# A change to a kernel

A Trainium2 kernel in Tile. Each change is traced through the code before it is run; then its result is given, and at the end why.

## The inputs

From the reference program:

~~~python
kernel_name = 'mk_cond_seq_d4_seqx_r8_4514a8'
~~~

The reference program's inputs, by name, type and shape:

~~~text
x: float32 [32, 128, 144]
cond_1152: float32 [32, 144]
L0_cond_w_mod: float32 [144, 864]
L0_cond_b_mod: float32 [864]
L0_cond_w_qkv: float32 [144, 432]
L0_cond_b_qkv: float32 [432]
L0_cond_g_q: float32 [9]
L0_cond_g_k: float32 [9]
L0_cond_w_proj: float32 [144, 144]
L0_cond_b_proj: float32 [144]
L0_cond_w1: float32 [144, 576]
L0_cond_b1: float32 [576]
L0_cond_w2: float32 [576, 144]
L0_cond_b2: float32 [144]
L1_cond_P: float32 [144, 64]
L1_cond_W: float32 [2016, 144]
L1_cond_b: float32 [2016]
L2_cond_W_qkv: float32 [144, 432]
L2_cond_b_qkv: float32 [432]
L2_cond_W_proj: float32 [144, 144]
L2_cond_b_proj: float32 [144]
L2_cond_W_fc1: float32 [144, 576]
L2_cond_b_fc1: float32 [576]
L2_cond_W_fc2: float32 [576, 144]
L2_cond_b_fc2: float32 [144]
L2_cond_W_ada: float32 [144, 864]
L2_cond_b_ada: float32 [864]
L3_cond_w_adaln: float32 [144, 864]
L3_cond_b_adaln: float32 [864]
L3_cond_w_qkv: float32 [144, 432]
L3_cond_b_qkv: float32 [432]
L3_cond_w_proj: float32 [144, 144]
L3_cond_b_proj: float32 [144]
L3_cond_w_gate: float32 [144, 4]
L3_cond_w1: float32 [4, 144, 576]
L3_cond_b1: float32 [4, 576]
L3_cond_w2: float32 [4, 576, 144]
L3_cond_b2: float32 [4, 144]
~~~

## The kernel

This version passes the check below. Parts that the changes do not touch are left out, as marked.

~~~python
from collections import defaultdict
from contextlib import ExitStack
import concourse.bass as bass
import concourse.tile as tile
from concourse import mybir
from concourse._compat import with_exitstack
F32 = mybir.dt.float32
U32 = mybir.dt.uint32
I32 = mybir.dt.int32
AF = mybir.ActivationFunctionType
ALU = mybir.AluOpType
AX = mybir.AxisListType
PSUM = bass.MemoryType.PSUM
DRAM = bass.MemoryType.DRAM
B, T, C = 32, 128, 144
KH = C // 2
CM, CR = 128, 16
NH, HD = 16, 9
FF = 4 * C
NFC = 5
SHARED = 8
NPC = 9
MLP_COLS = NFC * (128 + 128 + C)
PAIR_COLS = NPC * (256 + C)
D = 64
E = 4
G = 4
NG = B // G
EPS = 1e-6
SCALE = HD**-0.5
THETA = 2.0
NSQ = 18
NSQ1 = 4
KP = 80
NB2 = B // 2
SH_A, SH_M, SC_A, SC_M = range(4)
MODC = 4 * (CM + 32)
SLOT = 16
ONE = HD
RSQRT = 0x5F3759DF
TINY = 1e-18
ROWS = (0, 2, 1, 3)
K_ID, K_MASK, K_TRI, K_SU, K_I2, K_LEV = 0, 128, 130, 194, 338, 482
K_THR = K_LEV + 6 * D
K_WTS = K_THR + 2 * NSQ
K_ONES = K_WTS + 2 * NSQ
K_END = K_ONES + D
@with_exitstack
def tile_kernel(ctx: ExitStack, tc: tile.TileContext, a: dict, out: bass.AP):
    nc = tc.nc
    ctx.enter_context(tc.manual_schedule())
    const = ctx.enter_context(tc.tile_pool(name="const", bufs=1))
    small = ctx.enter_context(tc.tile_pool(name="small", bufs=4))
    work = ctx.enter_context(tc.tile_pool(name="work", bufs=2))
    dram = ctx.enter_context(tc.tile_pool(name="dram", bufs=1, space=DRAM))
    ps_o = ctx.enter_context(tc.tile_pool(name="ps_o", bufs=1, space=PSUM))
    ps_m = ctx.enter_context(tc.tile_pool(name="ps_m", bufs=7, space=PSUM))
    def bank(shape, name):
        n = 1
        for s in shape[1:]:
            n *= s
        t = ps_m.tile([128, 512], F32, tag="m", name=name)
        v = t[: shape[0], :n]
        if len(shape) == 3:
            v = v.rearrange("p (a b) -> p a b", b=shape[2])
        elif len(shape) == 4:
            v = v.rearrange("p (a b c) -> p a b c", b=shape[2], c=shape[3])
        return v
    cst = const.tile([128, K_END], F32, name="cst")
    ident = cst[:, K_ID : K_ID + 128]
    rmask = cst[:, K_MASK : K_MASK + 2]
    x_sb = const.tile([128, B, C], F32, name="x_sb")
    def load_x(g):
        nc.sync.dma_start(
            x_sb[:, g * G : (g + 1) * G, :],
            a["x"][g * G : (g + 1) * G].rearrange("b t c -> t b c"),
        )
    def load(pool, name, q=None):
        t = pool.tile(list(a[name].shape), F32, name=name)
        (q or nc.sync).dma_start(t, a[name])
        return t
    mlps = const.tile([128, MLP_COLS + 2048], F32, name="mlps")
    hid = const.tile([128, NPC, G, T], F32, name="hid")
    prep = ExitStack()
    pp = prep.enter_context(tc.tile_pool(name="prep", bufs=1))
    pq = prep.enter_context(tc.tile_pool(name="prep_qr", bufs=1))
    pe = prep.enter_context(tc.tile_pool(name="prep_expm", bufs=1))
    def mat(name, tag=None):
        tag = tag or name
        if tag in ("pow1", "pow2"):
            at0 = MLP_COLS + 1024 * (tag == "pow2")
            return mlps[:, at0 : at0 + 1024].rearrange("p (b d) -> p b d", d=D)
        if tag in ("hi", "even_lo"):
            at0 = 4 + 2 * (tag == "hi")
            t = hid[:, at0 : at0 + 2].rearrange("p a i t -> p (a i t)")
            return t.rearrange("p (b d) -> p b d", d=D)
        return pe.tile([128, NB2, D], F32, tag=tag, name=name)
    def load_wmod(l, tags):
        w = []
        for k, tag in enumerate(tags):
            t = mat(f"{l}_wmod{k}", tag).rearrange("p b d -> p (b d)")[:KP, : MODC + 2 * C]
            nc.sync.dma_start(t, a[f"{l}_wmod"][:, k, :])
            w.append(t)
        return w
    cond = pp.tile([B, C], F32, name="cond")
    at = pp.tile([128, C + 1], F32, name="at")
# ... lines 107 to 112 left out
    gqk = const.tile([128, 2], F32, name="gqk")
# ... lines 114 to 118 left out
    def load_attn(pool, l, q=None):
        p = Block()
        for k in ("wqk", "wqkR", "wv", "wvR", "wproj"):
            setattr(p, k, load(pool, f"{l}_{k}", q))
        return p
    def views(t, n1, n2):
        p = Block()
        p.w1, p.w1R = t[:, : n1 * 128], t[:, n1 * 128 : n1 * 256]
        p.w2 = t[:, n1 * 256 : n1 * 256 + n2 * C].rearrange("p (m c) -> p m c", c=C)
        return p
    def load_mlp(l, at0):
        t = mlps[:, at0 : at0 + MLP_COLS]
        nc.sync.dma_start(t, a[f"{l}_mlp"])
        MLPS.append(views(t, NFC, NFC))
    MLPS = []
# ... lines 134 to 138 left out
    NI = 8
    w4s = []
    def load_W4(c):
        wt = mat(f"wt{c}", ("pow3", "pow4", "even_lo", "odd_lo")[c % 4])[:KP]
        wt = wt.rearrange("p (k i) d -> p k i d", k=2)
        nc.sync.dma_start(wt, a["W4"][:, :, c * NI : (c + 1) * NI, :])
        w4s.append(wt)
# ... lines 146 to 149 left out
    neghalf = const.tile([128, 8], F32, name="neghalf")
    nc.vector.memset(neghalf, -0.5)
    half = const.tile([128, 1], F32, name="half")
    nc.vector.memset(half, 0.5)
    before = const.tile([128, E, E], F32, name="before")
# ... lines 155 to 159 left out
    def ring(shape, name, n, fill):
        bufs = []
        for i in range(n):
            t = const.tile(shape, F32, name=f"{name}{i}")
            fill(t)
            bufs.append(t)
        state = {"i": 0}
        def take():
            state["i"] += 1
            return bufs[(state["i"] - 1) % n]
        return take
    def zeros(t):
        nc.gpsimd.memset(t, 0.0)
    def fill_v(t):
        nc.gpsimd.memset(t, 0.0)
        tv = t.rearrange("p (q r) s -> p q r s", r=2)
        for r in range(2):
            nc.gpsimd.memset(tv[:, :, r, r * SLOT + ONE : r * SLOT + ONE + 1], 1.0)
    def fill_qk(t):
        nc.gpsimd.memset(t, 0.0)
        for i in range(2):
            nc.gpsimd.memset(t[:, 16 + 8 * i : 24 + 8 * i, ONE + i : ONE + i + 1], 1.0)
    nc.gpsimd.memset(hid[:, SHARED], 0.0)
    nc.gpsimd.memset(hid[64:65, SHARED], 1.0)
    take_xr = ring([128, 128], "xr", 7, zeros)
    take_nm = ring([128, 128], "nm", 2, zeros)
    take_qk = ring([128, 32, SLOT], "qkn", 2, fill_qk)
    take_v = ring([128, 2 * NH, 32], "vaug", 2, fill_v)
    cs = pp.tile([B, 2, KH + 1], F32, name="cs")
    nc.vector.memset(cs[:, :, KH : KH + 1], 1.0)
    nc.scalar.activation(cs[:, :, :KH], cond.rearrange("b (k p) -> b k p", p=KH), AF.Silu)
    csT = pp.tile([KH + 1, 2, B], F32, name="csT")
    pst = bank([KH + 1, 2, B], "ps_cs")
    for k in range(2):
        nc.tensor.transpose(pst[:, k, :], cs[:, k, :], ident[:B, :B])
    nc.vector.tensor_copy(csT, pst)
    def rows4(i):
        return slice(32 * i, 32 * i + 32)
    gates = dram.tile([3, 2, B * C], F32, name="gates")
    modM, modR = [], []
    def modulations(n):
        w = w_mods[n]
        mm = const.tile([128, 4, B], F32, name=f"modM{n}")
        mr = const.tile([128, 4, B], F32, name=f"modR{n}")
# ... lines 204 to 220 left out
    def layer_gates(n):
# ... lines 222 to 230 left out
        gsb = pp.tile([B, 2 * C], F32, tag="gsb", name=f"gsb{n}")
# ... lines 232 to 236 left out
    def load_gates(layer, g, n):
        t = work.tile([128, G, C], F32, tag=f"gates{n}", name=f"gates_{layer}_{g}_{n}")
        nc.sync.dma_start(
            t.rearrange("p b c -> p (b c)"),
            gates[layer, n, g * G * C : (g + 1) * G * C].partition_broadcast(128),
        )
        return t
    uT = const.tile([128, C], F32, name="uT")
    uM = const.tile([128, D], F32, name="uM")
    uR = const.tile([128, D], F32, name="uR")
    rotU = const.tile([128, NB2, C], F32, name="rotU")
    qr_rest = 3 * D
    def prep_qr():
        u0 = pq.tile([128, D], F32, name="u0")
        ssa = pq.tile([128, D], F32, name="ssa")
        rca = pq.tile([128, D], F32, name="rca")
        tau = pq.tile([128, D], F32, name="tau")
        tri = cst[:, K_TRI : K_TRI + D]
        for j in range(D):
# ... lines 256 to 260 left out
            row = small.tile([128, C + 1], F32, tag="qrr", name=f"qrr{j}", bufs=2)
            s = small.tile([128, 8], F32, tag="qr", name=f"qr{j}")
            d, al, n2, nrm, m, den, w = (s[:, i : i + 1] for i in range(7))
            ss, rec, uj = (t[:, j : j + 1] for t in (ssa, rca, u0))
            junk = small.tile([128, C], F32, tag="qrj", name=f"qrj{j}", bufs=2)
            junk2 = small.tile([128, C + 1], F32, tag="qrk", name=f"qrk{j}", bufs=1)
# ... lines 267 to 292 left out
        v = pq.tile([D, C], F32, name="v")
        nc.vector.tensor_tensor(v, at[:D, :C], cst[:D, K_SU : K_SU + C], ALU.mult)
        dg = pq.tile([D, 2, D], F32, name="dg")
# ... lines 296 to 298 left out
        tc_ = pq.tile([D, 1], F32, name="tauc")
# ... lines 300 to 304 left out
        vt = pq.tile([KH, 2, D], F32, name="vt")
# ... lines 306 to 310 left out
        ml = pq.tile([D, 6, D], F32, name="ml")
# ... lines 312 to 315 left out
        xs = pq.tile([D, 2, D], F32, name="xs")
# ... lines 317 to 319 left out
        yt = pq.tile([D, D], F32, name="yt")
# ... lines 321 to 332 left out
        y = pq.tile([D, C], F32, name="y")
# ... lines 334 to 339 left out
        ur = pq.tile([D, 128], F32, name="ur")
# ... lines 341 to 348 left out
    def prep_expm():
# ... lines 350 to 353 left out
        sgn = pe.tile([128, D], F32, name="sgn")
# ... lines 355 to 390 left out
        rs_ = pe.tile([128, NB2], F32, name="rowsum")
# ... lines 392 to 395 left out
        norm = pe.tile([NB2, 2], F32, name="norm")
# ... lines 397 to 400 left out
        used = pe.tile([NB2, 2, NSQ], F32, name="used")
        vals = pe.tile([NB2, 2, NSQ + 1], F32, name="vals")
# ... lines 403 to 428 left out
        more = pe.tile([1, 1], mybir.dt.int32, name="more")
        nc.vector.tensor_reduce(more, psm, AX.X, ALU.max)
        step = pe.tile([128, NB2, NSQ + 1], F32, name="step")
# ... lines 432 to 438 left out
        def product(ps, lhs, rhs, c):
            for b in range(NB4):
                for h in range(2):
                    rows = slice(h * D, (h + 1) * D)
                    nc.tensor.matmul(
                        ps[rows, b * D : (b + 1) * D],
                        lhs[rows, c * NB4 + b, :], rhs[rows, c * NB4 + b, :],
                        start=True, stop=True,
                    )
        def products(lhs, rhs, name, take):
            for c in range(2):
                ps = bank([128, 512], f"{name}_{c}")
                product(ps, lhs, rhs, c)
                take(
                    slice(c * NB4, (c + 1) * NB4), ps.rearrange("p (b d) -> p b d", d=D)
                )
                yield
# ... lines 456 to 479 left out
        def sum_and_difference(bs, ps):
            nc.vector.tensor_tensor(rot[:, bs, :], even[:, bs, :], ps, ALU.add)
            nc.vector.tensor_tensor(rotT[:, bs, :], even[:, bs, :], ps, ALU.subtract)
        yield from products(odd, am, "ps_odd", sum_and_difference)
        def square(t):
            mask = step[:, :, t : t + 1].bitcast(U32).to_broadcast([128, NB2, D])
            for c in range(2):
                bs = slice(c * NB4, (c + 1) * NB4)
                pss = []
                for n, (x, y) in enumerate(((rotT, rot), (rot, rotT))):
                    ps = bank([128, 512], f"ps_sq{t}_{c}_{n}")
                    product(ps, x, y, c)
                    pss.append(ps.rearrange("p (b d) -> p b d", d=D))
                nc.vector.copy_predicated(rot[:, bs, :], mask[:, bs, :], pss[0])
                nc.vector.copy_predicated(rotT[:, bs, :], mask[:, bs, :], pss[1])
                yield
# ... lines 496 to 505 left out
    def prep_rot(rotT):
        for b in range(0, NB2, 2):
            ps = bank([128, 2, C], f"ps_ru{b}")
            for i in range(2):
                for h in range(2):
                    rows = slice(h * D, (h + 1) * D)
                    nc.tensor.matmul(
                        ps[rows, i, :], rotT[rows, b + i, :], uT[rows, :], start=True, stop=True
                    )
            nc.scalar.copy(rotU[:, b : b + 2, :], ps)
            yield
    PARAMS = {0: L0}
    st = defaultdict(dict)
    gr = defaultdict(dict)
    def of(s):
        layer, b = divmod(s, B)
        return layer, b, (layer, b // G), b % G
    def ln_stats(pairs):
        n = len(pairs)
        name = "_".join(f"{kind}{s}" for s, kind in pairs)
        mv = small.tile([128, n, 2], F32, tag="mv", name=f"mv_{name}")
        for k, (s, kind) in enumerate(pairs):
            bs = small.tile([128, 6], F32, tag="st", name=f"st_{kind}_{s}")
            nc.vector.bn_stats(bs, x_sb[:, of(s)[1], :])
            nc.vector.bn_aggr(mv[:, k, :], bs)
        rs = small.tile([128, 2, n], F32, tag="rs", name=f"rs_{name}")
# ... lines 532 to 534 left out
        for k, (s, kind) in enumerate(pairs):
            b = of(s)[1]
            minus, r = rs[:, 1, k : k + 1], rs[:, 0, k : k + 1]
            xh = work.tile([128, CM], F32, tag="xh", name=f"xh_{kind}_{s}", bufs=3)
# ... lines 539 to 546 left out
    def ln_T(s, kind):
        layer, b, g, i = of(s)
        if i == 0:
            for k in ("hM", "hR"):
                gr[g][f"{k}_{kind}"] = work.tile(
# ... lines 552 to 562 left out
    def both(main, rest, rest_first):
        for k, products in enumerate((rest, main) if rest_first else (main, rest)):
            for ps, x, y in products:
                nc.tensor.matmul(ps, x, y, start=k == 0, stop=k == 1)
            if k == 0:
                yield
    def by_token(g, kind, i0, n, w, wR, name, rest_first=False):
        hM, hR = gr[g][f"hM_{kind}"], gr[g][f"hR_{kind}"]
        pss = [bank([128, w.shape[1]], f"{name}_{i0 + i}") for i in range(n)]
        yield from both(
            [(ps, hM[:, i0 + i, :], w) for i, ps in enumerate(pss)],
            [(ps, hR[rows4(i), i0 + i, :], wR[rows4(i)]) for i, ps in enumerate(pss)],
            rest_first,
        )
        return pss
    def by_token0(g, i0, n, w, wR, name):
        hM, hR = gr[g]["hM_a"], gr[g]["hR_a"]
        ps = bank([128, n, w.shape[1]], f"{name}_{i0}")
        for i in range(n):
            nc.tensor.matmul(ps[:, i, :], hM[:, i0 + i, :], w, start=True, stop=False)
            nc.tensor.matmul(ps[:, i, :], hR[:, i0 + i, :], wR, start=False, stop=True)
        return ps
    def qk_tiles(g):
        if "qT" not in gr[g]:
            name = f"{g[0]}_{g[1]}"
            gr[g]["qT"] = work.tile([128, 2, G * T], F32, tag="qT", name=f"qT_{name}")
            gr[g]["kT"] = work.tile([128, 4, G * T], F32, tag="kT", name=f"kT_{name}")
        return gr[g]["qT"], gr[g]["kT"]
# ... lines 591 to 606 left out
    def qk_masked(g):
        kT, ks = gr[g].pop("k")
        for t, k in enumerate(ks):
            nc.vector.tensor_scalar(kT[:, t, :], k, rmask[:, 0:1], None, ALU.mult)
    QS = [128, 32, HD]
    def qk0_project(s):
        layer, b, g, i = of(s)
        ps = by_token0(g, i, 1, L0.wqk, L0.wqkR, f"ps_qk_{g[1]}")[:, 0, :]
        raw = work.tile(QS, F32, tag="qkraw", name=f"qkraw_{s}")
        sq = work.tile(QS, F32, tag="qksq", name=f"qksq_{s}", bufs=1)
        nc.scalar.copy(raw.rearrange("p s d -> p (s d)"), ps)
        nc.scalar.activation(sq.rearrange("p s d -> p (s d)"), ps, AF.Square, scale=1.0 / 3.0)
        st[s]["raw"], st[s]["sq"] = raw, sq
    def qk0_variance(s):
        va = small.tile([128, 32], F32, tag="qkv", name=f"qkv_{s}", bufs=2)
        nc.vector.tensor_reduce(va, st[s].pop("sq"), AX.X, ALU.add)
        nc.gpsimd.tensor_scalar(va, va, 1.0, EPS, ALU.mult, ALU.add)
        st[s]["va"] = va
    def qk0_guess(s):
        va = st[s]["va"]
        y = small.tile([128, 32], F32, tag="qky", name=f"qky_{s}", bufs=2)
        nc.vector.tensor_scalar(
            y.bitcast(I32), va.bitcast(I32), 1, None, ALU.logical_shift_right
        )
        nc.vector.tensor_scalar(y.bitcast(I32), y.bitcast(I32), -1, RSQRT, ALU.mult, ALU.add)
        st[s]["y"] = y
    def qk0_newton(s, eng=nc.gpsimd):
        va, y = st[s]["va"], st[s]["y"]
        h = small.tile([128, 32], F32, tag="qkh", name=f"qkh_{s}", bufs=1)
        eng.tensor_tensor(h, va, y, ALU.mult)
        eng.tensor_tensor(h, h, y, ALU.mult)
        eng.tensor_scalar(h, h, -0.5, 1.5, ALU.mult, ALU.add)
        eng.tensor_tensor(y, y, h, ALU.mult)
    def qk0_divide(s):
        qk = take_qk()
        nc.vector.tensor_tensor(
            qk[:, :, :HD], st[s].pop("raw"), st[s].pop("y").unsqueeze(2).to_broadcast(QS), ALU.mult
        )
        st[s]["qk"] = qk
    def qk0_T(s):
        layer, b, g, i = of(s)
        qT, kT = qk_tiles(g)
        qk = st[s].pop("qk")
        cols = slice(i * T, (i + 1) * T)
        ps = bank([128, 4, T], f"ps_qkT_{s}")
# ... lines 652 to 657 left out
        nc.scalar.mul(kT[:, 2:, cols], ps[:, 2:, :], rmask[:, 1:2])
    def values(g, i0, n, rest_first=False):
        p = PARAMS[g[0]]
        if g[0] == 0:
            ps = by_token0(g, i0, n, p.wv, p.wvR, f"ps_v_{g[1]}")
            pss, copy = [ps.rearrange("p b c -> p (b c)")], nc.scalar.copy
        else:
            pss = yield from by_token(g, "a", i0, n, p.wv, p.wvR, f"ps_v_{g[0]}_{g[1]}", rest_first)
            copy = nc.vector.tensor_copy
        pair = take_v()
        for i in range(n):
            st[g[0] * B + g[1] * G + i0 + i]["v"] = pair[:, i * NH : (i + 1) * NH, :]
        m = 8 * n // len(pss)
        for i, ps in enumerate(pss):
            v = pair[:, 2 * m * i : 2 * m * (i + 1), :].rearrange("p (q r) s -> p q (r s)", r=2)
            src = ps.rearrange("p (q r d) -> p q r d", r=2, d=HD)
            copy(v[:, :, :HD], src[:, :, 0, :])
            copy(v[:, :, 48 : 48 + HD], src[:, :, 1, :])
    def largest_T(s, ot):
        st[s]["nmT"] = bank([128, T], f"ps_nm_{s}") if ot is None else ot[:, 3 * T : 4 * T]
        nc.tensor.transpose(st[s]["nmT"], st[s].pop("nm"), ident)
    def largest(s):
        layer, b, g, i = of(s)
        q2 = work.tile([128, 2, T], F32, tag="q2", name=f"q2_{s}")
        nc.vector.tensor_tensor(
            q2, gr[g]["qT"][:, :, i * T : (i + 1) * T],
            st[s].pop("nmT").unsqueeze(1).to_broadcast([128, 2, T]), ALU.add,
        )
        st[s]["q2"] = q2
    def scores(s, w, n):
        mm = ([], [])
        if s is not None:
            layer, b, g, i = of(s)
            qT, kT = gr[g]["qT"], gr[g]["kT"].rearrange("p (r t) n -> p r t n", t=2)
            cols = slice(i * T, (i + 1) * T)
            ps = [bank([128, 4 * T], f"ps_s_{s}_{n}_{e}") for e in range(2)]
            if n == 0:
                st[s]["nm"] = take_nm()
            for t in range(2):
                for e in range(2):
                    rows = rows4(2 * n + e)
                    o = ps[e].rearrange("p (r t k) -> p r t k", r=2, t=2)[:, :, t, :]
                    mm[0].append((o, qT[rows, t, cols], kT[rows, :, t, cols]))
        if w is not None:
            layer, b, g, i = of(w)
            kT, q2 = gr[g]["kT"], st[w]["q2"]
            cols = slice(i * T, (i + 1) * T)
            pw = [bank([128, 4 * T], f"ps_w_{w}_{n}_{e}") for e in range(2)]
            for k in range(4):
                for e in range(2):
                    rows = rows4(2 * (1 - n) + e)
                    mm[1].append((pw[e][:, k * T : (k + 1) * T], kT[rows, k, cols], q2[rows, k % 2, :]))
        order = []
        for t in range(2):
            order += mm[0][2 * t : 2 * t + 2] + mm[1][4 * t : 4 * t + 4]
        for o, x, y in order:
            nc.tensor.matmul(o, x, y, start=True, stop=True)
        if s is not None:
            nmv = st[s]["nm"].rearrange("p (q s) -> p q s", s=SLOT)
            for e, view in enumerate(ps):
                at0 = 4 * n + 2 * e
                nc.vector.tensor_reduce(
                    nmv[:, at0 : at0 + 2, ONE : ONE + 2],
                    view.rearrange("p (r t k) -> p r t k", t=2, k=T), AX.X, ALU.max, negate=True,
                )
        if w is not None:
            pr = work.tile([128, 8, T], F32, tag="pr", name=f"pr_{w}_{n}", bufs=4)
            for e, view in enumerate(pw):
                nc.scalar.activation(
                    pr[:, 4 * e : 4 * e + 4, :].rearrange("p s q -> p (s q)"), view, AF.Exp,
                    scale=SCALE,
                )
            st[w]["pr", 1 - n] = pr
    def weigh(s):
        ot = ps_o.tile([128, 512], F32, tag="o", name=f"ps_o_{s}")
        st[s]["ot"] = ot
        po = ot[:, : 2 * T].rearrange("p (t q) -> p t q", t=2)
        v, prs = st[s].pop("v"), [st[s].pop(("pr", n)) for n in range(2)]
        for t in range(2):
            for r in range(2):
                for j in ROWS:
                    nc.tensor.matmul(
                        po[rows4(j), t, :], v[:, 4 * j + 2 * t + r, :],
                        prs[j // 2][:, 4 * (j % 2) + 2 * r + t, :],
                        start=r == 0, stop=r == 1,
                    )
        on = work.tile([128, 2, T], F32, tag="on", name=f"on_{s}")
        nc.scalar.copy(on, po)
        st[s]["on"] = on
    def sums(s):
        po = st[s]["ot"][:, : 2 * T].rearrange("p (t q) -> p t q", t=2)
        for t in range(2):
            nc.tensor.transpose(po[:, t, :], st[s]["on"][:, t, :], ident)
        den = po.rearrange("p t (s c) -> p t s c", c=SLOT)[:, :, :, ONE]
        rd = small.tile([128, 2, 8], F32, tag="rd", name=f"rd_{s}")
        nc.vector.reciprocal(rd, den)
        rdx = work.tile([128, 2, 8, SLOT], F32, tag="rdx", name=f"rdx_{s}")
        nc.vector.tensor_copy(rdx, rd.unsqueeze(3).to_broadcast([128, 2, 8, SLOT]))
        st[s]["rdx"] = rdx
    def divide_T(s):
        po = st[s]["ot"][:, : 2 * T].rearrange("p (t q) -> p t q", t=2)
        rdx = st[s].pop("rdx")
        for t in range(2):
            nc.tensor.transpose(po[:, t, :], rdx[:, t, :, :].rearrange("p s c -> p (s c)"), ident)
    def divide(s):
        po = st[s]["ot"][:, : 2 * T].rearrange("p (t q) -> p t q", t=2)
        oT = work.tile([128, 2, T], F32, tag="oT", name=f"oT_{s}")
        nc.vector.tensor_tensor(oT, st[s].pop("on"), po, ALU.mult)
        st[s]["oT"] = oT
    sums_later = []
    def residual(b, ps, gate, name, later=False):
        def add():
            nc.gpsimd.tensor_tensor(x_sb[:, b, :], x_sb[:, b, :], t, ALU.add)
        t = work.tile([128, C], F32, tag="res", name=f"res_{name}", bufs=3)
        nc.vector.tensor_tensor(t, ps, gate, ALU.mult)
        if later:
            sums_later.append(add)
        else:
            add()
    def project_out(s):
        layer, b, g, i = of(s)
        oT, w = st[s].pop("oT"), PARAMS[layer].wproj
        ps = bank([128, C], f"ps_pj_{s}")
        for t in range(2):
            nc.tensor.matmul(ps, oT[:, t, :], w[:, t, :], start=t == 0, stop=t == 1)
        residual(b, ps, gr[g]["ga"][:, i, :], f"a_{s}", layer == 0)
    def fc1(g, p, name, m, to, rest_first):
# ... lines 785 to 787 left out
        tiles = [rows4((m + i) % 3) for i in range(len(to))]
# ... lines 789 to 793 left out
        t = small.tile([128, 1], F32, tag="gelu", name=f"gelu_{name}_{m}", bufs=1)
        nc.scalar.activation(t, half, AF.Gelu_apprx_tanh)
        for ps, i in zip(pss, to):
            n = 64 if g[0] < 2 and i == SHARED else 128
            nc.scalar.activation(hid[:n, i], ps[:n], AF.Gelu_apprx_tanh)
    def fc2(g, w2, i, first, name):
        ps = bank([128, C], f"ps_f_{name}")
        for m in range(NFC):
            at0 = first + m if m < NFC - 1 else SHARED
            nc.tensor.matmul(ps, hid[:, at0, i, :], w2[:, m, :], start=m == 0, stop=m == NFC - 1)
        return ps
    def mlp1(g, m, to, rest_first):
        return fc1(g, MLPS[g[0]], f"{g[0]}_{g[1]}", m, to, rest_first)
    def mlp2(g, i):
        b = g[1] * G + i
        ps = fc2(g, MLPS[g[0]].w2, i, 0, f"{g[0]}_{b}")
        residual(b, ps, gr[g]["gm"][:, i, :], f"m_{g[0]}_{b}")
    def rotate_T(n):
        xM = work.tile([128, G, T], F32, tag="xM", name=f"xM_{n}", bufs=1)
        xR = work.tile([128, G, T], F32, tag="xR", name=f"xR_{n}", bufs=1)
# ... lines 814 to 824 left out
    def rotate_in(n):
        xM, xR = gr.pop(("rot", n))
        ps = bank([128, 2, T], f"ps_z_{n}")
        for u, x in ((uM, xM), (uR, xR)):
            for h in range(2):
                nc.tensor.matmul(
                    ps[h * D : (h + 1) * D], u, x[:, 2 * h : 2 * h + 2, :],
                    start=u is uM, stop=u is uR,
                )
        zT = work.tile([128, 8, T], F32, tag="pr", name=f"zT_{n}", bufs=4)[:, :2, :]
        nc.scalar.copy(zT, ps)
        gr["rot", n] = zT
    def rotate(n):
        zT = gr.pop(("rot", n))
        for i in (0, 2, 1, 3):
            b, rows = n * G + i, slice(i // 2 * D, i // 2 * D + D)
            ps = bank([128, C], f"ps_d_{b}")
            nc.tensor.matmul(
                ps, zT[rows, i % 2, :], rotU[rows, 2 * n + i % 2, :], start=True, stop=True
            )
            nc.vector.tensor_tensor(x_sb[:, b, :], x_sb[:, b, :], ps, ALU.add)
    def gate_logits(g):
        gr[g]["lg"] = lg = small.tile([128, G, E], F32, tag="lg", name=f"lg_{g[1]}", bufs=2)
        pss = yield from by_token(g, "m", 0, G, L3.wgate, L3.wgateR, f"ps_g_{g[1]}")
        for i, ps in enumerate(pss):
            nc.vector.tensor_copy(lg[:, i, :], ps)
    def expert_ranks(g):
# ... lines 852 to 854 left out
        cw = small.tile(sh, F32, tag="cw", name=f"cw_{g[1]}", bufs=2)
        rank = small.tile(sh, F32, tag="rank", name=f"rank_{g[1]}", bufs=2)
        one = small.tile([128, G, 1], F32, tag="one", name=f"one_{g[1]}", bufs=2)
        gt = small.tile(sh4, F32, tag="gt", name=f"gt_{g[1]}", bufs=2)
        eq = small.tile(sh4, F32, tag="eq", name=f"eq_{g[1]}", bufs=2)
# ... lines 860 to 870 left out
    def expert_weights(g):
        lg, (cw, rank, one) = gr[g].pop("lg"), gr[g]["cw"]
        nc.scalar.activation(lg, lg, AF.Exp)
        nc.vector.tensor_tensor(cw, lg, rank, ALU.mult)
        nc.vector.tensor_reduce(one, cw, AX.X, ALU.add)
        nc.vector.reciprocal(one, one)
        nc.vector.tensor_tensor(cw, cw, one.to_broadcast([128, G, E]), ALU.mult)
        gr[g]["cw"] = cw
    def moe_bias(g, i):
        if i == 0:
            gr[g]["acc"] = late.tile([128, G, C], F32, tag="acc", name=f"acc_{g[1]}", bufs=2)
        acc = gr[g]["acc"][:, i, :]
        for e in range(E):
            w = gr[g]["cw"][:, i, e : e + 1]
            t = acc
            if e:
                t = late.tile([128, C], F32, tag="bias", name=f"bias_{g[1]}_{i}_{e}", bufs=2)
            nc.gpsimd.tensor_scalar(t, L3.b2[:, e, :], w, 0.0, ALU.mult, ALU.add)
            if e:
                nc.gpsimd.tensor_tensor(acc, acc, t, ALU.add)
    def moe1(g, pair, part, rest_first):
        to = ((0, 1, 2), (SHARED, 3, 4), (5, 6, 7))[part]
        return fc1(g, PAIRS[pair], f"3_{g[1]}_{pair}", 3 * part, to, rest_first)
    def shared_by_gate(g, pair):
        cwx = late.tile([128, G, 2, 64], F32, tag="cwx", name=f"cwx_{g[1]}_{pair}", bufs=1)
        cw = gr[g]["cw"][:, :, 2 * pair : 2 * pair + 2]
        nc.gpsimd.tensor_copy(cwx, cw.unsqueeze(3).to_broadcast([128, G, 2, 64]))
        yield
        ps = bank([128, G, T], f"ps_cw_{g[1]}_{pair}")
        for i in range(G):
            nc.tensor.transpose(ps[:, i, :], cwx[:, i, :, :].rearrange("p e c -> p (e c)"), ident)
        nc.vector.tensor_tensor(hid[:, SHARED], hid[:, SHARED], ps, ALU.mult)
# ... lines 903 to 917 left out
    def moe_out(g):
        acc, n = gr[g]["acc"], g[1]
        xg = x_sb[:, n * G : (n + 1) * G, :]
        nc.gpsimd.tensor_tensor(acc, acc, gr[g]["gm"], ALU.mult)
        nc.gpsimd.tensor_tensor(xg, xg, acc, ALU.add)
        nc.sync.dma_start(out[n * G : (n + 1) * G].rearrange("b t c -> t b c"), xg)
    late = L3 = None
    PAIRS = []
    def load_pair(n, t):
        nc.sync.dma_start(t, a[f"L3_{n}_mlp"])
        PAIRS.append(views(t, NPC, NPC))
    def load_late():
        nonlocal late, L3
        prep.close()
        late = ctx.enter_context(tc.tile_pool(name="late", bufs=1))
        q = nc.sync
        PARAMS[1] = load_attn(late, "L2", q)
        load_mlp("L2", MLP_COLS)
        PARAMS[2] = L3 = Block()
        for k in ("wgate", "wgateR"):
            setattr(L3, k, load(late, f"L3_{k}", q))
        load_pair(0, late.tile([128, PAIR_COLS], F32, name="pair0"))
# ... lines 940 to 955 left out
    g2 = const.tile([128, 1], F32, name="g2")
    def without_means():
        nc.vector.tensor_scalar(g2, gqk[:, 0:1], gqk[:, 1:2], None, ALU.mult)
        wm = pp.tile([128, 32], F32, name="wm")
        for w in (L0.wqk, L0.wqkR):
            wh = w.rearrange("p (s d) -> p s d", d=HD)
            nc.vector.tensor_reduce(wm, wh, AX.X, ALU.add)
            nc.vector.tensor_scalar(wm, wm, 1.0 / HD, None, ALU.mult)
            nc.vector.tensor_tensor(wh, wh, wm.unsqueeze(2).to_broadcast([128, 32, HD]), ALU.subtract)
    def first_gates():
        layer_gates(0)
        w_mods.append(load_wmod("L3", ("pow1", "pow2")))
    prep_last = None
    rot_T = []
    def prepare_qr(tick, gap):
        nonlocal prep_qr, prep_last, qr_rest
        if late is not None:
# ... lines 973 to 986 left out
        elif prep_last and next(prep_last, 0) == 0:
            load_late()
    def prepare_expm(tick, gap):
        nonlocal prep_expm
        if prep_expm and (tick >= 0 and gap in ("b", "z") or (tick, gap) == (-2, "z")):
            said = next(prep_expm, 0)
            if said == 0:
                prep_expm = None
            elif said is not None:
                rot_T.append(said)
    GAP = 7
    first = (0, B + GAP, 2 * B + GAP)
    at_tick = {first[l] + b: l * B + b for l in range(3) for b in range(B)}
    gaps = defaultdict(list)
    stats = defaultdict(list)
    def put(tick, gap, f, *args):
        gaps[tick, gap].append((f, args))
    def put2(tick, gap, to, f, *args):
        halves = []
        def first_half():
            halves.append(f(*args))
            next(halves[0])
        def second_half():
            for _ in halves[0]:
                pass
        put(tick, gap, first_half)
        put(tick, to, second_half)
    for layer in range(3):
        ahead = 5 if layer == 0 else 6
        for n in range(NG):
            g = (layer, n)
            t0 = first[layer] + n * G
            for i in range(G):
                s = layer * B + n * G + i
                if layer == 1 and i == 0:
                    put(t0 - ahead - 2, "d", rotate_T, n)
                    put(t0 - ahead - 1, "b", rotate_in, n)
                    put(t0 - ahead - 1, "d", rotate, n)
                stats[t0 + i - ahead].append((s, "a"))
                stats[t0 + i + 3].insert(0, (s, "m"))
                if layer < 2:
                    put(t0 + i - ahead + 1, "b", ln_T, s, "a")
                else:
                    put(t0 + i - ahead, "d", ln_T, s, "a")
                if layer == 0:
                    put(t0 + i + 4, "a", ln_T, s, "m")
                else:
                    put(t0 + i + 3, "d", ln_T, s, "m")
                if layer == 0:
                    put(t0 + i - 3, "c", qk0_project, s)
                    put(t0 + i - 3, "z", qk0_variance, s)
                    put(t0 + i - 2, "b", qk0_guess, s)
                    if s == 0:
                        for gap in "bbc":
                            put(-2, gap, qk0_newton, s, nc.vector)
                    else:
                        put(t0 + i - 2, "b", qk0_newton, s)
                        put(t0 + i - 1, "t", qk0_newton, s)
# ... lines 1045 to 1047 left out
            if layer == 0:
                for i in (0, 2):
                    put(t0 + i // 2, "b", lambda g=g, i=i: list(values(g, i, 2)))
            elif layer == 1:
                put2(t0, "stats", "b", values, g, 0, 2, True)
                put2(t0 + 1, "stats", "b", values, g, 2, 2, True)
            else:
                put2(t0, "c", "c", values, g, 0, 2, True)
                put2(t0 + 1, "den", "pre1", values, g, 2, 2)
            if layer:
                put2(t0 - 2, "c", "c", qk_chunks, g)
                put(t0 - 2, "z", qk_masked, g)
            if layer == 0:
                put2(t0 + 10, "stats", "b", mlp1, g, 0, (0, 1, 2), True)
                put2(t0 + 11, "d", "d", mlp1, g, 3, (3, SHARED), False)
                for i in range(G):
                    put(t0 + 12 + i // 2, "bd"[i % 2], mlp2, g, i)
            elif layer == 1:
                put2(t0 + 8, "c", "c", mlp1, g, 0, (0, 1, 2), True)
                put2(t0 + 9, "c", "c", mlp1, g, 3, (3, SHARED), True)
                for i in range(G):
                    put(t0 + (10, 10, 11, 11)[i], "bdbc"[i], mlp2, g, i)
            else:
                put2(t0 + 7, "den", "pre1", gate_logits, g)
                put(t0 + 8, "e", expert_ranks, g)
                put(t0 + 8, "stats", expert_weights, g)
                for i in range(G):
                    put(t0 + 8 + i // 2, "cdab"[i], moe_bias, g, i)
                for pair in range(2):
                    at_ = t0 + 8 + 2 * pair
                    put2(at_, "stats", "b0", moe1, g, pair, 0, True)
                    put2(at_, "den", "pre1", moe1, g, pair, 1, False)
                    put2(at_ + 1, "stats", "b0", moe1, g, pair, 2, True)
                    put2(at_, "stats", "y1", shared_by_gate, g, pair)
                    put(at_, "d", moe2, g, 2 * pair, 0)
# ... lines 1083 to 1092 left out
    put(first[1] + B + 7, "d", lambda: load_pair(1, mlps[:, :PAIR_COLS]))
    def fill(tick, gap):
        prepare_qr(tick, gap)
        while (tick, gap) == (last_prep, "d") and late is None:
            prepare_qr(tick, gap)
            prepare_expm(tick, gap)
        if gap == ("t" if tick < 0 else "den" if tick < first[1] else "stats") and tick in stats:
            ln_stats(stats.pop(tick))
        for f, args in gaps.pop((tick, gap), ()):
            f(*args)
        prepare_expm(tick, gap)
    last_prep = first[1] - 8
    for tick in range(-6, first[2] + B + 14):
        s0, s1, s2 = (at_tick.get(tick - k) for k in range(3))
        for layer in range(3):
            for n in range(NG):
                if tick == first[layer] + n * G:
                    gr[layer, n]["ga"] = load_gates(layer, n, 0)
                if tick == first[layer] + n * G + (6 if layer else 9):
                    gr[layer, n]["gm"] = load_gates(layer, n, 1)
        fill(tick, "a")
        while sums_later:
            sums_later.pop()()
        fill(tick, "e")
        fill(tick, "t")
        scores(s0, s1, 0)
        fill(tick, "stats")
        if s2 is not None:
            weigh(s2)
        fill(tick, "b0")
        fill(tick, "b")
        fill(tick, "den")
        if s2 is not None:
            sums(s2)
        fill(tick, "pre1")
        scores(s0, s1, 1)
        fill(tick, "c")
        joined = tick >= first[1]
        if s2 is not None:
            divide_T(s2)
        fill(tick, "y1")
        if s2 is not None and not joined:
            divide(s2)
        fill(tick, "y2")
        if not joined:
            fill(tick, "d")
        if s0 is not None:
            largest_T(s0, st[s2]["ot"] if s2 is not None and joined else None)
        if s2 is not None and joined:
            divide(s2)
        if s0 is not None:
            largest(s0)
        fill(tick, "z")
        if joined:
            fill(tick, "d")
        if s2 is not None:
            project_out(s2)
    assert not gaps and not stats, (sorted(gaps), sorted(stats))
_ATTN = {
    "L0": ("L0_cond_w_qkv", "L0_cond_b_qkv", "L0_cond_w_proj", "L0_cond_b_proj"),
# ... lines 1153 to 1155 left out
_MOD = {
# ... lines 1157 to 1181 left out
def kernel(**inputs):
# ... lines 1183 to 1192 left out
    def halves(w, b):
        out = np.zeros((KP, 2, w.shape[1]), w.dtype)
        out[:KH] = w.reshape(2, KH, -1).transpose(1, 0, 2)
        out[KH, 1] = b
        return out
    def main_and_rest(name, w, b, n):
        arrays[name] = np.ascontiguousarray(w[:CM])
        rest = np.zeros((4, 32, w.shape[1]), w.dtype)
        rest[:n, :CR] = w[CM:]
        rest[:n, CR] = b
        arrays[f"{name}R"] = rest.reshape(128, -1)
# ... lines 1204 to 1224 left out
    def mlp(name, w1, b1, w2):
        rest = np.zeros((128, w1.shape[1]), w1.dtype)
        for m in range(w1.shape[1] // 128):
            k, cols = m % 3, slice(128 * m, 128 * m + 128)
            rest[32 * k : 32 * k + CR, cols] = w1[CM:, cols]
            rest[32 * k + CR, cols] = b1[cols]
        w2 = w2.reshape(-1, 128, C).transpose(1, 0, 2).reshape(128, -1)
        arrays[f"{name}_mlp"] = np.hstack([w1[:CM], rest, w2])
# ... lines 1233 to 1277 left out
    for k, v in arrays.items():
        v = np.ascontiguousarray(v)
        feeds[f"in_{k}"] = v
        aps[k] = nc.dram_tensor(f"in_{k}", v.shape, mybir.dt.from_np(v.dtype), kind="ExternalInput").ap()
    out = nc.dram_tensor("out_x", (B, T, C), F32, kind="ExternalOutput").ap()
# ... lines 1283 to 1287 left out
~~~

## The check

Each version is built for the chip and then run in the instruction-level simulator with its race detector on. The run must end, and the outputs must be finite and agree with the reference within bounds. A version can fail by a data race, a semaphore race, a deadlock, NaN or inf, wrong values, a read of memory that it has not written, or a refusal by the build. The simulator fills memory that was never written with NaN and refuses most reads of bytes that still belong to an earlier tile. Tile gives a tile its slot at its first write; tiles of one tag take their slots in the order in which the code first writes them, while other ready work may be reordered; a deadlock over slots is found when the kernel is built.

## Change 1, to the kernel above

~~~diff
--- before.py
+++ after.py
@@ -183,7 +183,11 @@
     nc.gpsimd.memset(hid[64:65, SHARED], 1.0)
     take_xr = ring([128, 128], "xr", 7, zeros)
     take_nm = ring([128, 128], "nm", 2, zeros)
-    take_qk = ring([128, 32, SLOT], "qkn", 2, fill_qk)
+    qkb = const.tile([128, 2, 32, SLOT], F32, name="qkb")
+    qks = [qkb[:, i] for i in range(2)]
+    for t in qks:
+        fill_qk(t)
+    onb, oTb, rdxb = (const.tile([128, 4, T], F32, name=k) for k in ("onb", "oTb", "rdxb"))
     take_v = ring([128, 2 * NH, 32], "vaug", 2, fill_v)
     cs = pp.tile([B, 2, KH + 1], F32, name="cs")
     nc.vector.memset(cs[:, :, KH : KH + 1], 1.0)
@@ -638,7 +642,7 @@
         eng.tensor_scalar(h, h, -0.5, 1.5, ALU.mult, ALU.add)
         eng.tensor_tensor(y, y, h, ALU.mult)
     def qk0_divide(s):
-        qk = take_qk()
+        qk = qks[s % 2]
         nc.vector.tensor_tensor(
             qk[:, :, :HD], st[s].pop("raw"), st[s].pop("y").unsqueeze(2).to_broadcast(QS), ALU.mult
         )
@@ -673,8 +677,8 @@
             src = ps.rearrange("p (q r d) -> p q r d", r=2, d=HD)
             copy(v[:, :, :HD], src[:, :, 0, :])
             copy(v[:, :, 48 : 48 + HD], src[:, :, 1, :])
-    def largest_T(s, ot):
-        st[s]["nmT"] = bank([128, T], f"ps_nm_{s}") if ot is None else ot[:, 3 * T : 4 * T]
+    def largest_T(s):
+        st[s]["nmT"] = bank([128, T], f"ps_nm_{s}")
         nc.tensor.transpose(st[s]["nmT"], st[s].pop("nm"), ident)
     def largest(s):
         layer, b, g, i = of(s)
@@ -684,7 +688,19 @@
             st[s].pop("nmT").unsqueeze(1).to_broadcast([128, 2, T]), ALU.add,
         )
         st[s]["q2"] = q2
-    def scores(s, w, n):
+    def whole(t):
+        return t.rearrange("p a b c -> p (a b c)")
+    def take_pr(s, n):
+        v = None
+        if s >= 2 * B:
+            if (2 * (s - 2 * B) + n) % 5 == 4:
+                v = whole(qkb)
+        elif s >= B and s % 3 == 0:
+            v = whole(hid[:, 4 + 2 * n : 6 + 2 * n])
+        if v is not None:
+            return v.rearrange("p (h q) -> p h q", q=T)
+        return work.tile([128, 8, T], F32, tag="pr", name=f"pr_{s}_{n}", bufs=4)
+    def scores(s, w, n, at_once=False):
         mm = ([], [])
         if s is not None:
             layer, b, g, i = of(s)
@@ -702,7 +718,12 @@
             layer, b, g, i = of(w)
             kT, q2 = gr[g]["kT"], st[w]["q2"]
             cols = slice(i * T, (i + 1) * T)
-            pw = [bank([128, 4 * T], f"ps_w_{w}_{n}_{e}") for e in range(2)]
+            pw = [
+                ps_o.tile([128, 4 * T], F32, tag="o", name=f"ps_w_{w}_{n}_{e}")
+                if at_once and n == e == 0
+                else bank([128, 4 * T], f"ps_w_{w}_{n}_{e}")
+                for e in range(2)
+            ]
             for k in range(4):
                 for e in range(2):
                     rows = rows4(2 * (1 - n) + e)
@@ -721,49 +742,53 @@
                     view.rearrange("p (r t k) -> p r t k", t=2, k=T), AX.X, ALU.max, negate=True,
                 )
         if w is not None:
-            pr = work.tile([128, 8, T], F32, tag="pr", name=f"pr_{w}_{n}", bufs=4)
+            pr = take_pr(w, n)
             for e, view in enumerate(pw):
                 nc.scalar.activation(
                     pr[:, 4 * e : 4 * e + 4, :].rearrange("p s q -> p (s q)"), view, AF.Exp,
                     scale=SCALE,
                 )
             st[w]["pr", 1 - n] = pr
-    def weigh(s):
-        ot = ps_o.tile([128, 512], F32, tag="o", name=f"ps_o_{s}")
-        st[s]["ot"] = ot
-        po = ot[:, : 2 * T].rearrange("p (t q) -> p t q", t=2)
-        v, prs = st[s].pop("v"), [st[s].pop(("pr", n)) for n in range(2)]
-        for t in range(2):
-            for r in range(2):
-                for j in ROWS:
-                    nc.tensor.matmul(
-                        po[rows4(j), t, :], v[:, 4 * j + 2 * t + r, :],
-                        prs[j // 2][:, 4 * (j % 2) + 2 * r + t, :],
-                        start=r == 0, stop=r == 1,
-                    )
-        on = work.tile([128, 2, T], F32, tag="on", name=f"on_{s}")
+    def of_pair(t, ss):
+        return t if len(ss) == 2 else t[:, 2 * (ss[0] % 2) : 2 * (ss[0] % 2) + 2]
+    def weigh(ss):
+        n = 2 * len(ss)
+        po = ps_o.tile([128, 512], F32, tag="o", name=f"ps_o_{ss[0]}")[:, : n * T]
+        po = po.rearrange("p (t q) -> p t q", q=T)
+        for k, s in enumerate(ss):
+            v, prs = st[s].pop("v"), [st[s].pop(("pr", n)) for n in range(2)]
+            for t in range(2):
+                for r in range(2):
+                    for j in ROWS:
+                        nc.tensor.matmul(
+                            po[rows4(j), 2 * k + t, :], v[:, 4 * j + 2 * t + r, :],
+                            prs[j // 2][:, 4 * (j % 2) + 2 * r + t, :],
+                            start=r == 0, stop=r == 1,
+                        )
+        on = of_pair(onb, ss)
         nc.scalar.copy(on, po)
-        st[s]["on"] = on
-    def sums(s):
-        po = st[s]["ot"][:, : 2 * T].rearrange("p (t q) -> p t q", t=2)
-        for t in range(2):
-            nc.tensor.transpose(po[:, t, :], st[s]["on"][:, t, :], ident)
+        st[ss[0]]["po"], st[ss[0]]["on"] = po, on
+    def sums(ss):
+        n, po, on = 2 * len(ss), st[ss[0]]["po"], st[ss[0]]["on"]
+        for t in range(n):
+            nc.tensor.transpose(po[:, t, :], on[:, t, :], ident)
         den = po.rearrange("p t (s c) -> p t s c", c=SLOT)[:, :, :, ONE]
-        rd = small.tile([128, 2, 8], F32, tag="rd", name=f"rd_{s}")
+        rd = small.tile([128, n, 8], F32, tag=f"rd{n}", name=f"rd_{ss[0]}", bufs=4 // n)
         nc.vector.reciprocal(rd, den)
-        rdx = work.tile([128, 2, 8, SLOT], F32, tag="rdx", name=f"rdx_{s}")
-        nc.vector.tensor_copy(rdx, rd.unsqueeze(3).to_broadcast([128, 2, 8, SLOT]))
-        st[s]["rdx"] = rdx
-    def divide_T(s):
-        po = st[s]["ot"][:, : 2 * T].rearrange("p (t q) -> p t q", t=2)
-        rdx = st[s].pop("rdx")
-        for t in range(2):
-            nc.tensor.transpose(po[:, t, :], rdx[:, t, :, :].rearrange("p s c -> p (s c)"), ident)
-    def divide(s):
-        po = st[s]["ot"][:, : 2 * T].rearrange("p (t q) -> p t q", t=2)
-        oT = work.tile([128, 2, T], F32, tag="oT", name=f"oT_{s}")
-        nc.vector.tensor_tensor(oT, st[s].pop("on"), po, ALU.mult)
-        st[s]["oT"] = oT
+        rdx = of_pair(rdxb, ss)
+        nc.vector.tensor_copy(
+            rdx.rearrange("p t (s c) -> p t s c", c=SLOT),
+            rd.unsqueeze(3).to_broadcast([128, n, 8, SLOT]),
+        )
+    def divide_T(ss):
+        po, rdx = st[ss[0]]["po"], of_pair(rdxb, ss)
+        for t in range(2 * len(ss)):
+            nc.tensor.transpose(po[:, t, :], rdx[:, t, :], ident)
+    def divide(ss):
+        oT = of_pair(oTb, ss)
+        nc.vector.tensor_tensor(oT, st[ss[0]].pop("on"), st[ss[0]].pop("po"), ALU.mult)
+        for k, s in enumerate(ss):
+            st[s]["oT"] = oT[:, 2 * k : 2 * k + 2]
     sums_later = []
     def residual(b, ps, gate, name, later=False):
         def add():
@@ -831,7 +856,7 @@
                     ps[h * D : (h + 1) * D], u, x[:, 2 * h : 2 * h + 2, :],
                     start=u is uM, stop=u is uR,
                 )
-        zT = work.tile([128, 8, T], F32, tag="pr", name=f"zT_{n}", bufs=4)[:, :2, :]
+        zT = whole(qkb)[:, : 2 * T].rearrange("p (k q) -> p k q", q=T)
         nc.scalar.copy(zT, ps)
         gr["rot", n] = zT
     def rotate(n):
@@ -999,6 +1024,8 @@
     at_tick = {first[l] + b: l * B + b for l in range(3) for b in range(B)}
     gaps = defaultdict(list)
     stats = defaultdict(list)
+    def in_one(tick):
+        return first[1] <= tick < first[2]
     def put(tick, gap, f, *args):
         gaps[tick, gap].append((f, args))
     def put2(tick, gap, to, f, *args):
@@ -1023,7 +1050,8 @@
                     put(t0 - ahead - 1, "b", rotate_in, n)
                     put(t0 - ahead - 1, "d", rotate, n)
                 stats[t0 + i - ahead].append((s, "a"))
-                stats[t0 + i + 3].insert(0, (s, "m"))
+                m0 = t0 + (3 + i if layer == 0 else 4 + i // 2 * 2)
+                stats[m0].insert(0, (s, "m"))
                 if layer < 2:
                     put(t0 + i - ahead + 1, "b", ln_T, s, "a")
                 else:
@@ -1031,7 +1059,7 @@
                 if layer == 0:
                     put(t0 + i + 4, "a", ln_T, s, "m")
                 else:
-                    put(t0 + i + 3, "d", ln_T, s, "m")
+                    put(m0, "d", ln_T, s, "m")
                 if layer == 0:
                     put(t0 + i - 3, "c", qk0_project, s)
                     put(t0 + i - 3, "z", qk0_variance, s)
@@ -1049,8 +1077,9 @@
                 for i in (0, 2):
                     put(t0 + i // 2, "b", lambda g=g, i=i: list(values(g, i, 2)))
             elif layer == 1:
-                put2(t0, "stats", "b", values, g, 0, 2, True)
-                put2(t0 + 1, "stats", "b", values, g, 2, 2, True)
+                at_ = t0 + (2 if t0 < first[2] - 8 else 1)
+                put2(at_, "stats", "b", values, g, 0, 2, True)
+                put2(at_ + 1, "stats", "b", values, g, 2, 2, True)
             else:
                 put2(t0, "c", "c", values, g, 0, 2, True)
                 put2(t0 + 1, "den", "pre1", values, g, 2, 2)
@@ -1063,10 +1092,11 @@
                 for i in range(G):
                     put(t0 + 12 + i // 2, "bd"[i % 2], mlp2, g, i)
             elif layer == 1:
-                put2(t0 + 8, "c", "c", mlp1, g, 0, (0, 1, 2), True)
-                put2(t0 + 9, "c", "c", mlp1, g, 3, (3, SHARED), True)
+                for k, to in enumerate(((0, 1, 2), (3, SHARED))):
+                    gap = "stats" if in_one(t0 + 8 + k) else "c"
+                    put2(t0 + 8 + k, gap, "c", mlp1, g, 3 * k, to, True)
                 for i in range(G):
-                    put(t0 + (10, 10, 11, 11)[i], "bdbc"[i], mlp2, g, i)
+                    put(t0 + (10, 10, 11, 11)[i], "bdcd"[i], mlp2, g, i)
             else:
                 put2(t0 + 7, "den", "pre1", gate_logits, g)
                 put(t0 + 8, "e", expert_ranks, g)
@@ -1115,38 +1145,44 @@
             sums_later.pop()()
         fill(tick, "e")
         fill(tick, "t")
-        scores(s0, s1, 0)
+        at_once = in_one(tick)
+        scores(s0, s1, 0, at_once)
+        if at_once:
+            scores(s0, s1, 1, True)
         fill(tick, "stats")
-        if s2 is not None:
-            weigh(s2)
+        joined = tick >= first[1]
+        ss = () if s2 is None or joined and s2 % 2 == 0 else (s2 - 1, s2) if joined else (s2,)
+        if ss:
+            weigh(ss)
         fill(tick, "b0")
         fill(tick, "b")
         fill(tick, "den")
-        if s2 is not None:
-            sums(s2)
+        if ss:
+            sums(ss)
         fill(tick, "pre1")
-        scores(s0, s1, 1)
+        if not at_once:
+            scores(s0, s1, 1)
         fill(tick, "c")
-        joined = tick >= first[1]
-        if s2 is not None:
-            divide_T(s2)
+        if ss:
+            divide_T(ss)
         fill(tick, "y1")
-        if s2 is not None and not joined:
-            divide(s2)
+        if ss and not joined:
+            divide(ss)
         fill(tick, "y2")
         if not joined:
             fill(tick, "d")
         if s0 is not None:
-            largest_T(s0, st[s2]["ot"] if s2 is not None and joined else None)
-        if s2 is not None and joined:
-            divide(s2)
+            largest_T(s0)
+        if ss and joined:
+            divide(ss)
         if s0 is not None:
             largest(s0)
         fill(tick, "z")
         if joined:
             fill(tick, "d")
-        if s2 is not None:
-            project_out(s2)
+        if ss:
+            for s in ss:
+                project_out(s)
     assert not gaps and not stats, (sorted(gaps), sorted(stats))
 _ATTN = {
     "L0": ("L0_cond_w_qkv", "L0_cond_b_qkv", "L0_cond_w_proj", "L0_cond_b_proj"),
~~~

### Trace

1. The hunks in order.
- `take_qk` becomes one const tile `qkb` with views `qks`. `onb`, `oTb`, `rdxb` are added as const [128,4,T].
- `largest_T` always takes a `ps_m` bank.
- `take_pr` places some `pr` tiles in `hid[:, 4:8]` or `qkb`.
- `scores` may put one `pw` in `ps_o`.
- `weigh`, `sums`, `divide_T` and `divide` handle one or two sequences.
- `zT` moves to `qkb`.
- Layer 1 and 2 "m" statistics move to `m0`, layer 1 `values` to t0+2 or t0+1, layer 1 `mlp1` to "stats", `mlp2` to "bdcd".
- The main loop issues both score halves at once for ticks 39 to 70, and weighs odd `s2` with `s2 - 1`.

2. Space. The removed work tags `on`, `oT` and `rdx` held 2 x 1 KiB each, 6 KiB in all, and the ring held 2 x 2 KiB. The new tiles are 3 x 2 KiB and 4 KiB, so the net is zero. `rd` was 4 x 64 B; now it is 2 x 64 plus 1 x 128. `mv` and `rs` reach n=3, 24 B, inside a 32 B padded slot. No growth that matters.

3. `qkb` contents. `qks[s % 2]` repeats the ring order, and `for t in qks: fill_qk(t)` writes zeros and ones first. Can `zT` destroy those ones while layer 0 needs them? Layer 0's last sequence has its scores at tick 31, so its transpose is issued before then. `rotate_in` runs at 39+4n-7 = 32, 36, ..., 60, and each `zT` is read at "d" of its own tick. The first layer 2 `pr` in `qkb` is index 4 (s=66, n=0), written at tick 74. The three uses are disjoint.

4. `pr` slots in layer 1. A pair is weighed after both halves of the next sequence are issued, so six tiles are live. For weigh(34,35) at tick 44, 34, 35 and 36 are live; 36 % 3 == 0 puts two in `hid`, leaving four for `bufs=4`. Any three consecutive numbers contain one multiple of 3. Reuse of `hid`: 36 is written at tick 44 and weighed at 46; 39 is written at 47. The count fits exactly.

5. `pr` slots in layer 2. Here `weigh` sits between the halves, so five consecutive indices are live, and one of every five goes to `qkb`. Index 4 (s=66) is weighed at tick 76 with 67. Index 9 (s=68, n=1) is written in the second `scores` of tick 76, after it. At the boundary, tick 72 weighs 62 and 63 with 63 in `hid`, leaving three work tiles live.

6. Other users of `hid[:, 4:8]`. The "hi" and "even_lo" matrices end with preparation, forced to finish at `last_prep` = 31. Layers 0 and 1 MLPs use 0 to 3 and SHARED. The experts start at 71+8 = 79, after the last read at 72. The view is 2*4*128 = 1024 = 8*128 columns, so shapes agree.

7. PSUM. With `at_once` the first call takes two score banks, one `ps_m` weight bank and `ps_o`; the second takes four, which makes 7+1. The `ps_o` weight tile is read by its `Exp` before `weigh` writes the next "o" tile; that one is last read by `divide`, before the next tick's scores. All seven banks have readers issued before "stats". Tile orders these.

8. Accumulation in `weigh`: per k and t, r=0 starts and r=1 stops in each quadrant before the next column group starts there. The Trainium skill's PSUM page says a start clears flags over bank x quadrant but not data. Earlier groups are complete, so their sums stand. `sums` overwrites `po` only after `nc.scalar.copy(on, po)` by dependency. The comprehension's `n` does not alter the outer `n`.

9. `values` delay. At t0+2 "b" and t0+3 "b" the values precede weigh at t0+3 "stats" for i=0,1 and t0+5 for i=2,3. The first is read one tick later. `take_v` has two buffers: t0=59 writes at 61 and 62, weighed at 62 and 64; t0=63 writes at 64 "b" and 65. Layer 2's second buffer is written at 72 "den"/"pre1", after weigh(62,63) at 72.

10. `hM_a` lifetime (allocation lines partly left out; two slots by pool default). Group n+2 first writes at t0+3 "b"; group n's last values are also at t0+3 "b" but were put by the earlier loop trip, so they run first. For t0=63 the t0+1 variant ends at 65 "b", ahead of layer 2's `ln_T` at 65 "d". This is why the exception exists.

11. Residual before statistics. i=0,1 project at t0+3 and their statistics are at t0+4; i=2,3 at t0+5 and t0+6. `mlp1` starts at t0+8, after `ln_T` at t0+6 "d". `mlp2` ends at t0+11 "d", before the next gelu at t0+12 "c". At tick 78 "d" the last `mlp2` was put before `load_pair`, so the weights are read first.

12. `xh` has `bufs=3`. At tick 43 `stats` gives (33,m), (32,m), (42,a), while 41's `xh` waits for `ln_T` at 43 "b". That is four, if `ln_T` is the last reader (its body is left out). Is there a cycle? The fourth write waits for PE to transpose 41. PE work before that is scores, whose banks are evacuated by instructions issued before `ln_stats`, plus at most three `mlp1` banks, or two `values` banks and one `mlp2` bank. No weigh falls there: at odd `m0` ticks `s2` is even. Nothing PE needs is behind the blocked write, so it is a stall that resolves. How the builder treats it under `manual_schedule` is not printed.

13. Names and legality. `in_one` is defined before use; no printed use of `take_qk`, `ot` or the old signatures remains. `divide` multiplies one SBUF by one PSUM operand. `st[s]["oT"]` is set for both members before `project_out`.

14. Weighing. No printed line gives an overwrite, missing producer or bank cycle. The riskiest new access is a `pr` in `hid` or `qkb`, closed by `s % 3 == 0`, the `% 5 == 4` rule and `weigh` preceding reuse. The remaining doubt is the fourth `xh`, a possible slot deadlock. The forecast is a pass.

Verdict before the run: it passes the check (chance of passing: 75 in 100).

### Result

The version passed the check. It also gave the right result on a Trainium2 chip.

## Why change 1 passed

A near version deadlocked:

~~~text
DeadlockException: Deadlock detected!
Tile gates_1_6_1_12653 (needed by I-12654, InstDMACopy from kernel.py::243) is waiting for a slot of tag 'gates1' of pool 'work' (bufs=2); all of that tag's slots are held by gates_1_4_1_11616, gates_1_5_1_12136.
Tile hM_a_64_12268 (needed by I-12273, InstActivation from kernel.py::563) is waiting for a slot of tag 'hM_a' of pool 'work' (bufs=2); all of that tag's slots are held by hM_a_56_11297, hM_a_60_11851.
Tile ps_o_56_12332 (needed by I-12333, InstMatmult from kernel.py::763) is waiting for a slot of tag 'o' of pool 'ps_o' (bufs=1); all of that tag's slots are held by ps_w_58_0_0_12277.
[cut]
~~~

From that version to this one:

~~~diff
--- before.py
+++ after.py
@@ -1078,6 +1078,7 @@
                     put(t0 + i // 2, "b", lambda g=g, i=i: list(values(g, i, 2)))
             elif layer == 1:
-                put2(t0 + 2, "stats", "b", values, g, 0, 2, True)
-                put2(t0 + 3, "stats", "b", values, g, 2, 2, True)
+                at_ = t0 + (2 if t0 < first[2] - 8 else 1)
+                put2(at_, "stats", "b", values, g, 0, 2, True)
+                put2(at_ + 1, "stats", "b", values, g, 2, 2, True)
             else:
                 put2(t0, "c", "c", values, g, 0, 2, True)
~~~

The change puts layer 1's `values` later, and these hold `hM_a` longer. Pool `work` has two slots for that tag (from the message).

With `at_ = t0 + (2 if t0 < first[2] - 8 else 1)`, the group at t0=63 reads its last `hM` at tick 65 "b". Layer 2's first `ln_T` is put at 71-6 = 65 "d", so that last reader is issued before the write that takes the slot. The t0=67 group likewise ends at 69 "b", before 69 "d".

The near version used `t0 + 3` for the second pair: tick 66, after `ln_T` at 65 "d". Its message shows `hM_a_64_12268`, written by an InstActivation, waiting on `hM_a_56_11297` and `hM_a_60_11851`. The cycle, likely: at tick 66 the `Exp` that frees `ps_w_58_0_0_12277` stands behind that activation on ScalarE, whose written order `tc.manual_schedule()` keeps. `ps_o_56_12332` in `weigh` waits for that slot, and the main-part matmuls at 66 "b", which would release `hM_a_56_11297`, follow `weigh` on TensorE. The `gates1` wait is likely downstream.

The rule, from the code and message: under `manual_schedule`, a tag's oldest tile needs its last reader issued before the write that reuses its slot, when later work of the blocked engine has to run before that reader can.

The trace in hindsight. The forecast was right. Step 10 decided it: "the t0+1 variant ends at 65 "b", ahead of layer 2's `ln_T` at 65 "d"" recounts as 63+1+1 = 65 against 71-6 = 65, and the near version's message confirms that this is what the exception guards. Step 14 named the `pr` tiles as riskiest; the near run broke at `hM_a`. The result settles the doubt of steps 12 and 14: the fourth `xh` makes no build deadlock. Steps 10 and 12 leaned on partly left-out lines (`ln_T`, `ln_stats`), and step 11 on the left-out part of `fc1` for where the gelu falls.

To carry over. When a change delays a tile's last reader, compare its tick and gap with the first write that reuses the slot, separately at a layer boundary where the next layer's schedule differs. Then see whether the blocked engine holds work that the late reader needs.
